# A change to a kernel

A Trainium2 kernel in raw Bass. Each change is traced through the code before it is run; then its result is given, and at the end why.

## The inputs

The reference program's inputs, by name, type and shape:

~~~text
x: float32 [8, 56, 128]
ctx_1024: float32 [8, 1500, 128]
g_xattn: float32 [1]
g_ffn: float32 [1]
L0_xattn_w_q: float32 [128, 1024]
L0_xattn_w_k: float32 [128, 1024]
L0_xattn_w_v: float32 [128, 1024]
L0_xattn_w_o: float32 [1024, 128]
L0_ffn_router_w: float32 [128, 14]
L0_ffn_rms_w: float32 [14, 128]
L0_ffn_w1: float32 [14, 128, 256]
L0_ffn_w2: float32 [14, 256, 128]
L0_ffn_rms_w_s: float32 [2, 128]
L0_ffn_w1_s: float32 [2, 128, 256]
L0_ffn_w2_s: float32 [2, 256, 128]
~~~

## The kernel

This version passes the check below. Parts that the changes do not touch are left out, as marked.

~~~python
from contextlib import ExitStack
import concourse.bass as bass
from concourse import mybir
FP32 = mybir.dt.float32
FP32R = mybir.dt.float32r
BF16 = mybir.dt.bfloat16
INT32 = mybir.dt.int32
ACT = mybir.ActivationFunctionType
ALU = mybir.AluOpType
AX = mybir.AxisListType
B, Q, D = 8, 56, 128
KEYS = 1500
HEADS, HEAD = 16, 64
INNER = HEADS * HEAD
ROUTED, SHARED, HIDDEN = 14, 2, 256
EXPERTS = ROUTED + SHARED
TOKENS = B * Q
P = 128
PAIRS = B // 2
ROWS = 2 * Q
SLOT = 64
BANK = 512
KC = 12
KP = KEYS // KC
CHUNKS = INNER // P
GROUPS = HEADS // 4
SCALE = HEAD ** -0.5
MASKED = -10000.0
LN_EPS = 1e-5
RMS_EPS = 1.1920929e-07
GATE_EPS = 1e-9
SCORE_LIMIT = 4900.0
CTX_COLS = KEYS * D // P
GUARD_LIMIT = SCORE_LIMIT ** 2 / (2 * SCALE ** 2 * D * P)
def head_of(group, i):
    return 8 * (group // 2) + 2 * i + group % 2
RING_JOBS = (
    [f"A{g}" for g in range(GROUPS)]
    + [f"K{s}" for s in range(8)] + ["xnT"] + [f"K{s}" for s in range(8, HEADS)]
    + [f"M{g}" for g in range(GROUPS)]
)
for _t in range(PAIRS):
    RING_JOBS += [f"P{_t}.{half}" for half in range(2)]
    RING_JOBS += [f"C{_t}.{bb}.{odd}" for bb in range(2) for odd in range(2)]
RING_BANKS = 4
WARM_PRODUCTS = 38
SPLIT_PRODUCTS = 10
LOOP_FROM = 4
UNROLL = 6
LOOP_STEPS = (EXPERTS - LOOP_FROM) // UNROLL
G_HEAD_STEPS = 4
G_BATCH_STEPS = 1 + HEADS * G_HEAD_STEPS
SPLIT_JOBS = [j for j in RING_JOBS if j[0] in "AP"]
ACT_JOBS = [j for j in RING_JOBS if j in SPLIT_JOBS or j[0] == "C"
            or (j != "xnT" and int(j.lstrip("KM")) % 2 == 0)]
DVE_JOBS = [j for j in RING_JOBS if j in SPLIT_JOBS or j not in ACT_JOBS]
STACK = SLOT + Q
def build(nc, A, out):
    ctx = ExitStack()
    with ctx:
        def sb(name, shape, dt=FP32):
            return ctx.enter_context(nc.sbuf_tensor(name, shape, dt))
        def pb(name, shape, dt=FP32):
            return ctx.enter_context(nc.psum_tensor(name, shape, dt))
        def sem(name):
            return ctx.enter_context(nc.semaphore(name))
        wkq_space = sb("wkq_space", [P, 2 * INNER])
        wkq = wkq_space[:, :].rearrange("p (n w c d) -> p n w c d", n=2, w=2, c=CHUNKS // 2)
        wvo = sb("wvo", [P, 2, CHUNKS, D])
        wvT, wo = wvo[:, 0, :, :], wvo[:, 1, :, :]
        A_hi = sb("A_hi", [P, HEADS, D], FP32R)
        A_lo = sb("A_lo", [P, HEADS, D], FP32R)
        M = wkq_space[:, :].rearrange("p (h d) -> p h d", h=HEADS)
# ... lines 74 to 76 left out
        xnT = sb("xnT", [P, B, SLOT])
# ... lines 78 to 91 left out
        hidden = [hidden_slots[:, s, :, :] for s in range(2)]
        square_junk = sb("square_junk", [P, CTX_COLS], BF16)
        ident = sb("ident", [P, P])
        mask_full = sb("mask_full", [P, Q])
        mask = sb("mask", [P, Q], FP32R)
        ident_r = sb("ident_r", [P, P], FP32R)
        causal_all = sb("causal_all", [Q, KC, 5])
        row_max = sb("row_max", [P, HEADS])
        row_sum = sb("row_sum", [P, HEADS])
# ... lines 101 to 111 left out
        guard_parts = sb("guard_parts", [P, GROUPS + B])
        guard_max = sb("guard_max", [P, 2])
        guard_pair = sb("guard_pair", [1, 2])
        guard_prod = sb("guard_prod", [1, 1])
        guard_ok = sb("guard_ok", [1, 1], INT32)
# ... lines 117 to 127 left out
        half = sb("half", [ROWS, PAIRS])
# ... lines 129 to 152 left out
        moe = h_rows
        def lay(space, at, rows, n):
            return space[0:rows, at:at + n]
        key_space = keyproj[:, :, :].rearrange("p h n -> p (h n)")
# ... lines 157 to 171 left out
        g_attn_dram = nc.dram_tensor("g_attn_dram", [TOKENS, D], FP32, kind="Internal").ap()
        ring = pb("ring", [P, RING_BANKS, BANK])
        score_ps = pb("score_ps", [P, 2, BANK])
        attn_ps = pb("attn_ps", [P, BANK])
        misc_ps = pb("misc_ps", [P, BANK])
        first_tiles = (PAIRS - 1) * ROWS
        h_parts = [(range(PAIRS - 1), slice(0, first_tiles), misc_ps),
                   ([PAIRS - 1], slice(first_tiles, TOKENS), attn_ps)]
        def logit_col(t):
            return first_tiles + t * ROUTED
# ... lines 182 to 202 left out
        S = {n: sem(n) for n in names}
        wkq_loaded = [sem(f"wkq_loaded{n}") for n in range(2)]
        ctx_loaded = [sem(f"ctx_loaded{n}") for n in range(B // 2)]
        def bank_of(job):
            return RING_JOBS.index(job) % RING_BANKS
        def evacuated(job):
            if job in DVE_JOBS:
                return S["dve_drained"], DVE_JOBS.index(job) + 1
            return S["act_drained"], ACT_JOBS.index(job) + 1
        def wait_bank_free(pe, job):
            n = RING_JOBS.index(job)
            if n >= RING_BANKS:
                pe.wait_ge(*evacuated(RING_JOBS[n - RING_BANKS]))
        def wait_filled(eng, job):
            eng.wait_ge(S["ring_filled"], RING_JOBS.index(job) + 1)
        def bank(job, cols=BANK, rows=P):
            return ring[0:rows, bank_of(job), 0:cols]
# ... lines 220 to 239 left out
        def _(sp):
            def context(n):
                batches = slice(2 * n, 2 * n + 2)
                sp.dma_start(ctx_all[:, batches, :],
                             A["ctx_1024"][batches, :, :].rearrange("b k d -> b (k d)")
                             .rearrange("b (p c) -> p b c", p=P)).then_inc(ctx_loaded[n], 16)
            for n in range(2):
                sp.dma_start(wkq[:, n, :, :, :], A["wkq"][:, n, :, :, :]).then_inc(wkq_loaded[n], 16)
            sp.dma_start(ctx_headT[:, :], A["ctx_headT"]).then_inc(S["ctx_headT_loaded"], 16)
            sp.dma_start(x_rows[:, :, :], A["x_rows"]).then_inc(S["x_loaded"], 16)
            sp.dma_start(columns[:, :], A["columns"]).then_inc(S["columns_loaded"], 16)
            sp.dma_start(ctx_head[:, :, :], A["ctx_head"]).then_inc(S["ctx_head_loaded"], 16)
            sp.dma_start(w1[:, 0:SHARED, :], A["w1_shared"]).then_inc(S["w1_shared_loaded"], 16)
            sp.dma_start(wvo[:, :, :, :], A["wvo"]).then_inc(S["wvo_loaded"], 16)
            for n in range(B // 2):
                context(n)
            sp.dma_start(w1[:, SHARED:EXPERTS, :], A["w1"]).then_inc(S["w1_loaded"], 16)
            sp.dma_start(w2[:, 0:SHARED, :, :], A["w2_shared"]).then_inc(S["w2_shared_loaded"], 16)
            sp.dma_start(w2[:, SHARED:EXPERTS, :, :], A["w2"]).then_inc(S["w2_loaded"], 16)
            out_rows = out.rearrange("b q d -> (b q) d").rearrange("(t p) d -> p t d", p=ROWS)
            for t in range(PAIRS):
                sp.wait_ge(S["result_ready"], t + 1)
                sp.dma_start(out_rows[:, t, :], moe[:, t, :]).then_inc(S["stored"], 16)
            sp.wait_ge(S["stored"], 16 * PAIRS)
        @block.gpsimd
        def _(pool):
            nc.gpsimd.memset(ident[:, :], 0.0).then_inc(S["ident_zero"], 1)
            nc.gpsimd.memset(minus_half[:, :], -0.5)
            pool.wait_ge(S["ident_zero"], 1)
            nc.gpsimd.affine_select(out=ident[:, :], in_=ident[:, :], compare_op=ALU.not_equal,
                                    fill=1.0, base=0, pattern=[[-1, P]], channel_multiplier=1)\
                .then_inc(S["ident_ready"], 1)
            nc.gpsimd.memset(mask_full[:, :], 0.0)
            nc.gpsimd.memset(causal_all[:, :, :], 0.0).then_inc(S["causal_zero"], 1)
            nc.gpsimd.memset(xnT[:, :, :], 0.0).then_inc(S["slots_zero"], 1)
            nc.gpsimd.memset(probs[:, :, :, :], 0.0).then_inc(S["probs_zero"], 1)
            pool.wait_ge(S["causal_zero"], 1)
            for s in range(2):
                rows = mask_full[s * SLOT:(s + 1) * SLOT, :]
                nc.gpsimd.affine_select(out=rows, in_=rows, compare_op=ALU.is_ge, fill=MASKED / SCALE,
                                        base=0, pattern=[[-1, Q]], channel_multiplier=1)\
                    .then_inc(S["causal_slots"], 1)
                pool.wait_ge(S["causal_slots"], s + 1)
            nc.gpsimd.affine_select(out=causal_all[:, :, :], in_=causal_all[:, :, :],
                                    compare_op=ALU.is_ge, fill=MASKED, base=0,
                                    pattern=[[-1, KC], [-KC, 5]], channel_multiplier=1)
            nc.gpsimd.tensor_copy(mask[:, :], mask_full[:, :])
            pool.wait_ge(S["ident_ready"], 1)
            nc.gpsimd.tensor_copy(ident_r[:, :], ident[:, :]).then_inc(S["causal_ready"], 1)
            nc.gpsimd.iota(rank[:, :, :], pattern=[[0, PAIRS], [-1, ROUTED]], base=ROUTED,
                           channel_multiplier=0, allow_small_or_imprecise_dtypes=True)
            nc.gpsimd.memset(half[:, :], 0.5).then_inc(S["moe_consts_ready"], 1)
            pool.wait_ge(S["moe_consts_ready"], 1)
            pool.wait_ge(S["ln1_var_ready"], 1)
            nc.gpsimd.tensor_tensor(ln_rstd[:, :], ln_var[:, :], minus_half[:, :], ALU.pow)\
                .then_inc(S["ln1_rstd_ready"], 1)
            def scale_w1(slot, e, weights, factors):
# ... lines 297 to 299 left out
                nc.gpsimd.tensor_tensor(w1_hi[slot][:, :], weights, scale, ALU.mult)\
                    .then_inc(S["w1_hi_ready"], 1)
                pool.wait_ge(S["w1_hi_ready"], e + 1)
                pool.wait_ge(S["w1_full_ready"], e + 1)
                nc.gpsimd.tensor_tensor(w1_lo[slot][:, :], w1_full[:, :],
                                        w1_hi[slot][:, :].bitcast(FP32), ALU.subtract)\
                    .then_inc(S["w1_scaled_ready"], 1)
            def scale_w1_static(e):
                if e:
                    pool.wait_ge(S["w1_scaled_ready"], e)
                scale_w1(e % 2, e, w1[:, e, :], rms_cols[:, e:e + 1])
            pool.wait_ge(S["xn_ready"], 1)
            pool.wait_ge(S["ctx_head_loaded"], 16)
            nc.gpsimd.tensor_copy(ctx_hi[:, :, :], ctx_head[:, :, :])\
                .then_inc(S["ctx_hi_ready"], 1)
# ... lines 315 to 328 left out
            nc.gpsimd.tensor_tensor(h_scale[:, 0:PAIRS - 1], h_base[:, 0:PAIRS - 1],
                                    minus_half[:, 0:PAIRS - 1], ALU.pow)\
                .then_inc(S["g_h_scale_ready"], 1)
            pool.wait_ge(S["ratio_square_ready"], 1)
            nc.gpsimd.tensor_tensor(ratio[:, :], ratio_square[:, :], half[:, :], ALU.pow)\
                .then_inc(S["ratio_ready"], 1)
            pool.wait_ge(S["w1_loaded"], 16)
            pool.wait_ge(S["hidden_filled"], 1)
            scale_w1_static(2)
            pool.wait_ge(S["hidden_filled"], 2)
            scale_w1_static(3)
            with pool.Fori(0, LOOP_STEPS) as i:
                for u in range(UNROLL):
                    e = i * UNROLL + (LOOP_FROM + u)
                    pool.wait_ge(S["hidden_filled"], e - 1)
                    pool.wait_ge(S["w1_scaled_ready"], e)
                    scale_w1((LOOP_FROM + u) % 2, e,
                             w1[:, bass.ds(e, 1), :].rearrange("p a f -> p (a f)"),
                             rms_cols[:, bass.ds(e, 1)])
        @block.tensor
        def _(pe):
            pe.wait_ge(S["warm_ready"], 1)
            def keep_warm(products, dst):
                for _n in range(products):
                    nc.tensor.matmul(dst, warm[:, :], warm[:, :], start=True, stop=True)
            keep_warm(WARM_PRODUCTS, misc_ps[:, 0:P])
            pe.wait_ge(S["ident_ready"], 1)
            for g in range(GROUPS):
                n = g // 2
                if g % 2 == 0:
                    pe.wait_ge(wkq_loaded[n], 16)
                wait_bank_free(pe, f"A{g}")
                r = HEAD * (g % 2)
                for i in range(4):
                    c = head_of(g, i) // 2 - 4 * n
                    last = nc.tensor.matmul(ring[:, bank_of(f"A{g}"), i * D:(i + 1) * D],
                                            wkq[r:r + HEAD, n, 0, c, :], wkq[r:r + HEAD, n, 1, c, :],
                                            start=True, stop=True)
                last.then_inc(S["ring_filled"], 1)
            def project_keys(s):
                job = f"K{s}"
                if s % 4 == 0:
                    pe.wait_ge(*evacuated(f"A{s // 4}"))
                if s == 0:
                    pe.wait_ge(S["ctx_headT_hi_ready"], 1)
                    pe.wait_ge(S["ctx_headT_lo_ready"], 1)
                wait_bank_free(pe, job)
                sums = ring[:, bank_of(job), 0:B * Q]
                nc.tensor.matmul(sums, A_hi[:, s, :], ctx_headT_hi[:, :], start=True, stop=False)
                nc.tensor.matmul(sums, A_hi[:, s, :], ctx_headT_lo[:, :], start=False, stop=False)
                nc.tensor.matmul(sums, A_lo[:, s, :], ctx_headT_hi[:, :], start=False, stop=True)\
                    .then_inc(S["ring_filled"], 1)
            for s in range(8):
                project_keys(s)
            pe.wait_ge(S["xn_ready"], 1)
            wait_bank_free(pe, "xnT")
            for t in range(PAIRS):
                last = nc.tensor.transpose(ring[:, bank_of("xnT"), t * ROWS:(t + 1) * ROWS],
                                           xn_rows[:, t, :], ident[0:ROWS, 0:ROWS])
            last.then_inc(S["ring_filled"], 1)
            def scores(t, half):
                if t:
                    pe.wait_ge(S["shifted_ready"], 2 * (t - 1) + half + 1)
                nc.tensor.matmul(score_ps[:, half, 0:8 * Q], ident_r[:, :],
                                 mask[:, :].unsqueeze(1).to_broadcast([P, 8, Q]),
                                 start=True, stop=False)
                for bb in range(2):
                    b = 2 * t + bb
                    last = nc.tensor.matmul(
                        score_ps[bb * SLOT:(bb + 1) * SLOT, half, 0:8 * Q],
                        xnT[:, b, :], keyproj[:, 8 * half:8 * half + 8, b * Q:(b + 1) * Q],
                        start=False, stop=True)
                last.then_inc(S["scores_ready"], 1)
            for s in range(8, 11):
                project_keys(s)
            pe.wait_ge(*evacuated("xnT"))
            pe.wait_ge(S["causal_ready"], 1)
            for s in (6, 7):
                pe.wait_ge(*evacuated(f"K{s}"))
            scores(0, 0)
            for s in range(11, HEADS):
                project_keys(s)
            def transpose_probs(t):
                for half in range(2):
                    pe.wait_ge(S["probs_ready"], 2 * t + half + 1)
                    job = f"P{t}.{half}"
                    wait_bank_free(pe, job)
                    for i in range(4):
                        h = 8 * half + 2 * i
                        last = nc.tensor.transpose(
                            ring[:, bank_of(job), i * P:(i + 1) * P],
                            probs[:, t % 2, h:h + 2, :].rearrange("p h s -> p (h s)"), ident[:, :])
                    last.then_inc(S["ring_filled"], 1)
            def mix_context(t, bb):
                cols = slice(bb * Q, (bb + 1) * Q)
                for n, (weights, moving) in enumerate(((ctx_hi, probs_hi), (ctx_lo, probs_hi),
                                                       (ctx_hi, probs_lo))):
                    for half in range(2):
                        if bb == 0 and n == 0:
                            pe.wait_ge(S["act_drained"], ACT_JOBS.index(f"P{t}.{half}") + 1)
                        if bb == 0 and n == 2:
                            pe.wait_ge(S["dve_drained"], DVE_JOBS.index(f"P{t}.{half}") + 1)
                    for odd in range(2):
                        job = f"C{t}.{bb}.{odd}"
                        if n == 0:
                            wait_bank_free(pe, job)
                        rows = slice(odd * SLOT, odd * SLOT + Q)
                        last = nc.tensor.matmul(ring[:, bank_of(job), 0:8 * Q],
                                                weights[rows, 2 * t + bb, :], moving[rows, :, cols],
                                                start=(n == 0), stop=(n == 2))
                        if n == 2:
                            last.then_inc(S["ring_filled"], 1)
            def attention_out(t):
                if t == 0:
                    pe.wait_ge(*evacuated("M3"))
                    pe.wait_ge(*evacuated("M2"))
                else:
                    pe.wait_ge(S["x1_ready"], t)
                for odd in range(2):
                    for bb in range(2):
                        pe.wait_ge(*evacuated(f"C{t}.{bb}.{odd}"))
                    for c in range(HEADS // 2):
                        s = 2 * c + odd
                        last = nc.tensor.matmul(attn_ps[0:ROWS, 0:D], mixT[:, s, :], M[:, s, :],
                                                start=(s == 0), stop=(s == HEADS - 1))
                last.then_inc(S["attn_done"], 1)
            def transpose_rows(part, filled):
                tiles, cols, sums = h_parts[part]
                for t in tiles:
                    last = nc.tensor.transpose(sums[:, t * ROWS:(t + 1) * ROWS], h_rows[:, t, :],
                                               ident[0:ROWS, 0:ROWS])
                last.then_inc(filled, 1)
            pe.wait_ge(S["wvo_loaded"], 16)
            for g in range(GROUPS):
                if g == 2:
                    for s in (14, 15):
                        pe.wait_ge(*evacuated(f"K{s}"))
                    scores(0, 1)
                wait_bank_free(pe, f"M{g}")
                r = HEAD * (g % 2)
                for i in range(4):
                    c = head_of(g, i) // 2
                    last = nc.tensor.matmul(ring[:, bank_of(f"M{g}"), i * D:(i + 1) * D],
                                            wvT[r:r + HEAD, c, :], wo[r:r + HEAD, c, :],
                                            start=True, stop=True)
                last.then_inc(S["ring_filled"], 1)
            for t in range(PAIRS):
                transpose_probs(t)
                if t == PAIRS - 1:
                    pe.wait_ge(S["guard_max_ready"], 1)
                    for k in range(2):
                        last = nc.tensor.transpose(misc_ps[0:1, k * P:(k + 1) * P],
                                                   guard_max[:, k:k + 1], ident[:, :])
                    last.then_inc(S["guard_rows_ready"], 1)
                    pe.wait_ge(S["shifted_ready"], 2 * PAIRS)
                    keep_warm(SPLIT_PRODUCTS, score_ps[:, 0, 0:P])
                if t == 0:
                    pe.wait_ge(S["ctx_lo_ready"], 1)
                if t + 1 < PAIRS:
                    scores(t + 1, 0)
                for bb in range(2):
                    mix_context(t, bb)
                if t + 1 < PAIRS:
                    scores(t + 1, 1)
                if t == PAIRS - 1:
                    pe.wait_ge(S["guard_ready"], 1)
                    ok = pe.value_load(guard_ok[0:1, 0:1], min_val=0, max_val=1)
                    pe.wait_ge(S["h_ready"], PAIRS - 1)
                    transpose_rows(0, S["hT_filled"])
                attention_out(t)
            with pe.If(ok < 1):
                with pe.Fori(0, B) as b:
                    pe.wait_ge(S["g_batch_ready"], b + 1)
                    pe.wait_ge(S["g_ctx_loaded"], (b + 1) * 16)
# ... lines 503 to 556 left out
            def output_tile(dst, slot, t, w2_chunk):
                for c in range(2):
                    last = nc.tensor.matmul(dst, hidden[slot][:, c, t * ROWS:(t + 1) * ROWS],
                                            w2_chunk(c), start=(c == 0), stop=(c == 1))
                return last
            def expert_output(place, slot, w2_chunk):
                for t in range(PAIRS):
                    last = output_tile(out_banks[place][0:ROWS, t * D:(t + 1) * D], slot, t, w2_chunk)
                last.then_inc(S["expert_done"], 1)
            def static_w2(e):
                return lambda c: w2[:, e, c, :]
# ... lines 568 to 608 left out
        def _(act):
            act.wait_ge(S["warm_ready"], 1)
            nc.scalar.activation(table_probe[:, :], warm[0:1, 0:1], ACT.Exp)\
                .then_inc(S["table_loaded"], 1)
            def evacuate_own(jobs):
                for job in jobs:
                    if job in ACT_JOBS:
                        dst, src = evacuation(job)
                        wait_filled(act, job)
                        nc.scalar.activation(dst[0], src, ACT.Copy).then_inc(S["act_drained"], 1)
            def square_sum(n, column, src):
                if n:
                    act.wait_ge(S["squares_done"], n)
                rows, cols = src.shape[0], src.shape[1]
                nc.scalar.activation(square_junk[0:rows, 0:cols], src, ACT.Square,
                                     accum_out=guard_parts[0:rows, column:column + 1])\
                    .then_inc(S["squares_done"], 1)
            def context_squares(batches):
                for b in batches:
                    act.wait_ge(ctx_loaded[b // 2], 16)
                    square_sum(GROUPS + b, GROUPS + b, ctx_all[:, b, :])
            def softmax_exp(t, half):
                p = probs[:, t % 2, 8 * half:8 * half + 8, 0:Q]
                act.wait_ge(S["shifted_ready"], 2 * t + half + 1)
                nc.scalar.activation(p, p, ACT.Exp, scale=SCALE).then_inc(S["exp_ready"], 1)
            evacuate_own(["A0"])
            act.wait_ge(S["ctx_headT_loaded"], 16)
            nc.scalar.activation(ctx_headT_hi[:, :], ctx_headT[:, :], ACT.Copy)\
                .then_inc(S["ctx_headT_hi_ready"], 1)
            evacuate_own(["A1", "A2", "A3", "K0"])
            for g in range(GROUPS):
                evacuate_own([f"K{2 * g + 2}"])
                act.wait_ge(*evacuated(f"A{g}"))
                square_sum(g, g, A_hi[:, 4 * g:4 * g + 4, :].rearrange("p h d -> p (h d)")
                           .bitcast(FP32))
            evacuate_own(["K10", "K12"])
            softmax_exp(0, 0)
            evacuate_own(["K14", "M0"])
            act.wait_ge(S["columns_loaded"], 16)
            act.wait_ge(S["table_loaded"], 1)
            nc.scalar.activation(tanh_col[:, :], gate_col[:, :], ACT.Tanh).then_inc(S["tanh_ready"], 1)
            evacuate_own(["M2"])
            softmax_exp(0, 1)
            context_squares([0, 1])
            for t in range(PAIRS):
                evacuate_own([f"P{t}.{half}" for half in range(2)])
                evacuate_own([f"C{t}.{bb}.{odd}" for bb in range(2) for odd in range(2)])
                for half in range(2):
                    if t + 1 < PAIRS:
                        softmax_exp(t + 1, half)
                context_squares([[2, 3], [4, 5], [6, 7], []][t])
            def round_rows(part, filled, ready):
                _tiles, cols, sums = h_parts[part]
                act.wait_ge(filled, part + 1)
                nc.scalar.activation(hT_hi[:, cols], sums[:, cols], ACT.Copy).then_inc(ready, 1)
            round_rows(0, S["hT_filled"], S["hT_hi_ready"])
            act.wait_ge(S["guard_ready"], 1)
            ok = act.value_load(guard_ok[0:1, 0:1], min_val=0, max_val=1)
            with act.If(ok < 1):
# ... lines 668 to 703 left out
            def copy_rows(part):
                _tiles, cols, sums = h_parts[part]
                act.wait_ge(S["hT_ready"], part + 1)
                nc.scalar.activation(hT[:, cols], sums[:, cols], ACT.Copy)\
                    .then_inc(S["hT_full_ready"], 1)
# ... lines 709 to 715 left out
            def silu(slot):
                nc.scalar.activation(hidden[slot], ring[:, 2 * slot:2 * slot + 2, 0:TOKENS],
                                     ACT.Silu).then_inc(S["hidden_ready"], 1)
# ... lines 719 to 734 left out
        def _(dve):
            steps = [0]
            def then_wait(instruction):
                steps[0] += 1
                instruction.then_inc(S["vector_steps"], 1)
                dve.wait_ge(S["vector_steps"], steps[0])
            def evacuate_own(jobs):
                for job in jobs:
                    if job in DVE_JOBS:
                        dst, src = evacuation(job)
                        if job in SPLIT_JOBS:
                            dve.wait_ge(S["act_drained"], ACT_JOBS.index(job) + 1)
                            nc.vector.tensor_tensor(dst[1], src, dst[0].bitcast(FP32), ALU.subtract)\
                                .then_inc(S["dve_drained"], 1)
                        else:
                            wait_filled(dve, job)
                            nc.vector.tensor_copy(dst[0], src).then_inc(S["dve_drained"], 1)
            def moments(rows):
                for t in range(PAIRS):
                    last = nc.vector.bn_stats(ln_stats[:, t, :], rows[:, t, :])
                then_wait(last)
                for t in range(PAIRS):
                    last = nc.vector.bn_aggr(ln_mv[:, t, :], ln_stats[:, t, :])
                then_wait(last)
            nc.vector.memset(warm[:, :], 0.0).then_inc(S["warm_ready"], 1)
            evacuate_own(["A0"])
            dve.wait_ge(S["ctx_headT_hi_ready"], 1)
            nc.vector.tensor_tensor(ctx_headT_lo[:, :], ctx_headT[:, :],
                                    ctx_headT_hi[:, :].bitcast(FP32), ALU.subtract)\
                .then_inc(S["ctx_headT_lo_ready"], 1)
            evacuate_own(["A1"])
            dve.wait_ge(S["x_loaded"], 16)
            moments(x_rows)
            nc.vector.tensor_scalar(ln_var[:, :], ln_mv[:, :, 1], LN_EPS, None, ALU.add)\
                .then_inc(S["ln1_var_ready"], 1)
            evacuate_own(["A2", "A3", "K1"])
            dve.wait_ge(S["ln1_rstd_ready"], 1)
            for t in range(PAIRS):
                last = nc.vector.tensor_scalar(xn_rows[:, t, :], x_rows[:, t, :], ln_mv[:, t, 0:1],
# ... lines 774 to 777 left out
            def half_heads(half):
                return slice(8 * half, 8 * half + 8)
            def per_head(column, half):
                return column[:, half_heads(half)].unsqueeze(2).to_broadcast([P, 8, Q])
            def softmax_shift(t, halves=(0, 1)):
                sums = [score_ps[:, half, 0:8 * Q].rearrange("p (h k) -> p h k", h=8)
                        for half in range(2)]
                for half in halves:
                    dve.wait_ge(S["scores_ready"], 2 * t + half + 1)
                    last = nc.vector.tensor_reduce(row_max[:, half_heads(half)], sums[half], AX.X,
                                                   ALU.max)
                then_wait(last)
                if t >= 2:
                    dve.wait_ge(S["ring_filled"], RING_JOBS.index(f"P{t - 2}.1") + 1)
                for half in halves:
                    nc.vector.tensor_tensor(probs[:, t % 2, half_heads(half), 0:Q], sums[half],
                                            per_head(row_max, half), ALU.subtract)\
                        .then_inc(S["shifted_ready"], 1)
            def softmax_normalise(t, halves=(0, 1)):
                for half in halves:
                    dve.wait_ge(S["exp_ready"], 2 * t + half + 1)
                    last = nc.vector.tensor_reduce(row_sum[:, half_heads(half)],
                                                   probs[:, t % 2, half_heads(half), 0:Q], AX.X, ALU.add)
                then_wait(last)
                heads = slice(8 * halves[0], 8 * halves[-1] + 8)
                then_wait(nc.vector.reciprocal(row_inv[:, heads], row_sum[:, heads]))
                for half in halves:
                    p = probs[:, t % 2, half_heads(half), 0:Q]
                    nc.vector.tensor_tensor(p, p, per_head(row_inv, half), ALU.mult)\
                        .then_inc(S["probs_ready"], 1)
            def first_residual(t):
                dve.wait_ge(S["attn_done"], t + 1)
                nc.vector.scalar_tensor_tensor(out=x1[:, t, :], in0=attn_ps[0:ROWS, 0:D],
                                               scalar=tanh_col[0:ROWS, 0:1], in1=x_rows[:, t, :],
                                               op0=ALU.mult, op1=ALU.add)\
                    .then_inc(S["x1_ready"], 1)
            def second_moments(tiles, after_step=then_wait):
                for t in tiles:
                    last = nc.vector.bn_stats(ln_stats[:, t, :], x1[:, t, :])
# ... lines 817 to 823 left out
            def normalised(t):
                return nc.vector.tensor_scalar(h_rows[:, t, :], x1[:, t, :], ln_mv[:, t, 0:1],
                                               h_scale[:, t:t + 1], ALU.subtract, ALU.mult)
            def subtract_hi(part, hi_ready, ready):
                _tiles, cols, sums = h_parts[part]
                dve.wait_ge(hi_ready, part + 1)
                nc.vector.tensor_tensor(hT_lo[:, cols], sums[:, cols], hT_hi[:, cols].bitcast(FP32),
                                        ALU.subtract).then_inc(ready, 1)
            evacuate_own(["K3", "K5", "K7", "xnT", "K9"])
            softmax_shift(0, [0])
            evacuate_own(["K11", "K13", "K15"])
            softmax_normalise(0, [0])
            evacuate_own(["M1"])
            softmax_shift(0, [1])
            evacuate_own(["M3"])
            softmax_normalise(0, [1])
            dve.wait_ge(S["tanh_ready"], 1)
            nc.vector.tensor_copy(gates[:, 0:SHARED, :], tanh_col[0:ROWS, 1:2].unsqueeze(2)
                                  .to_broadcast([ROWS, SHARED, PAIRS]))
            for t in range(PAIRS):
                if t == PAIRS - 1:
                    dve.wait_ge(S["squares_done"], GROUPS + B)
                    nc.vector.tensor_reduce(guard_max[:, 0:1], guard_parts[:, 0:GROUPS], AX.X, ALU.max)
                    nc.vector.tensor_reduce(guard_max[:, 1:2], guard_parts[:, GROUPS:GROUPS + B],
                                            AX.X, ALU.max).then_inc(S["guard_max_ready"], 1)
                evacuate_own([f"P{t}.{half}" for half in range(2)])
                if t == PAIRS - 1:
                    dve.wait_ge(S["guard_rows_ready"], 1)
                    then_wait(nc.vector.tensor_reduce(
                        guard_pair[:, :], misc_ps[0:1, 0:2 * P].rearrange("p (k n) -> p k n", k=2),
                        AX.X, ALU.max))
                    then_wait(nc.vector.tensor_tensor(guard_prod[:, :], guard_pair[:, 0:1],
                                                      guard_pair[:, 1:2], ALU.mult))
                    nc.vector.tensor_scalar(guard_ok[:, :], guard_prod[:, :], GUARD_LIMIT, None,
                                            ALU.is_lt).then_inc(S["guard_ready"], 1)
                if t + 1 < PAIRS:
                    softmax_shift(t + 1, [0])
                    softmax_shift(t + 1, [1])
# ... lines 862 to 864 left out
                    dve.wait_ge(S["h_scale_ready"], t)
                    normalised(t - 1).then_inc(S["h_ready"], 1)
                if t == PAIRS - 1:
                    dve.wait_ge(S["guard_ready"], 1)
                    ok = dve.value_load(guard_ok[0:1, 0:1], min_val=0, max_val=1)
                    subtract_hi(0, S["hT_hi_ready"], S["hT_ready"])
                first_residual(t)
# ... lines 872 to 922 left out
                def g_then_wait(instruction):
                    g_steps[0] += 1
                    instruction.then_inc(S["g_moment_steps"], 1)
                    dve.wait_ge(S["g_moment_steps"], g_steps[0])
# ... lines 927 to 942 left out
            def wide(col):
                return col[:, :].unsqueeze(2).to_broadcast([ROWS, PAIRS, ROUTED])
# ... lines 945 to 950 left out
            def static_gate(e):
                return lambda t: gates[:, e, t:t + 1]
# ... lines 953 to 1016 left out
    def by_head(w):
        return w.reshape(D, CHUNKS, P).transpose(2, 1, 0)
    def by_chunk(w):
        return w.reshape(CHUNKS, P, D).transpose(1, 0, 2)
    def by_expert(w1):
        return w1.transpose(1, 0, 2)
    def by_expert_chunk(w2):
        return w2.reshape(-1, 2, P, D).transpose(2, 0, 1, 3)
    i = {name: np.asarray(a) for name, a in inputs.items()}
    head = i["ctx_1024"][:, :Q, :]
    rows = head.transpose(1, 0, 2)
# ... lines 1028 to 1043 left out
def kernel(**inputs):
# ... lines 1045 to 1050 left out
    for name, a in layouts(inputs).items():
        a = _np.ascontiguousarray(a)
        arrays[f"in_{name}_dram"] = a
        args[name] = nc.dram_tensor(f"in_{name}_dram", a.shape, _mybir.dt.from_np(a.dtype),
                                    kind="ExternalInput").ap()
    out = nc.dram_tensor("out_0_dram", (B, Q, D), _mybir.dt.float32, kind="ExternalOutput").ap()
# ... lines 1057 to 1060 left out
~~~

## The check

Each version is built for the chip and then run in the instruction-level simulator with its race detector on. The run must end, and the outputs must be finite and agree with the reference within bounds. A version can fail by a data race, a semaphore race, a deadlock, NaN or inf, wrong values, a read of memory that it has not written, or a refusal by the build. The simulator fills memory that was never written with NaN and refuses most reads of bytes that still belong to an earlier tile. The race detector takes semaphore waits and drains, with what follows from them, as order. Queue order serves between TensorE's matmuls and transposes, except in the row-tile case below; on another engine it does not order a compute instruction's write after an earlier compute instruction's read, whatever the distance. It also counts as data races, when nothing orders them, two engines on one PSUM bank and 32-partition quadrant, reads included; two matmuls from different row tiles of one tiling mode into one bank and quadrant; and two Pool instructions in which different Q7 cores both read or both write the same 16 partitions, the cores being counted from each operand's start partition. A wait on an engine's compute instruction covers its earlier compute instructions. Most reads of SBUF or PSUM bytes last written under another tensor's name are refused, padding included.

## Change 1, to the kernel above

~~~diff
--- before.py
+++ after.py
@@ -29,14 +29,15 @@
 LN_EPS = 1e-5
 RMS_EPS = 1.1920929e-07
 GATE_EPS = 1e-9
+MASK_FACTOR = 25.0
 SCORE_LIMIT = 4900.0
 CTX_COLS = KEYS * D // P
 GUARD_LIMIT = SCORE_LIMIT ** 2 / (2 * SCALE ** 2 * D * P)
 def head_of(group, i):
     return 8 * (group // 2) + 2 * i + group % 2
 RING_JOBS = (
-    [f"A{g}" for g in range(GROUPS)]
-    + [f"K{s}" for s in range(8)] + ["xnT"] + [f"K{s}" for s in range(8, HEADS)]
+    ["A0", "A1"] + [f"K{s}" for s in range(4)] + ["A2", "A3"]
+    + [f"K{s}" for s in range(4, 8)] + ["xnT"] + [f"K{s}" for s in range(8, HEADS)]
     + [f"M{g}" for g in range(GROUPS)]
 )
 for _t in range(PAIRS):
@@ -44,7 +45,8 @@
     RING_JOBS += [f"C{_t}.{bb}.{odd}" for bb in range(2) for odd in range(2)]
 RING_BANKS = 4
 WARM_PRODUCTS = 38
-SPLIT_PRODUCTS = 10
+SPLIT_PRODUCTS = 12
+FOLD_PRODUCTS = 10
 LOOP_FROM = 4
 UNROLL = 6
 LOOP_STEPS = (EXPERTS - LOOP_FROM) // UNROLL
@@ -52,7 +54,7 @@
 G_BATCH_STEPS = 1 + HEADS * G_HEAD_STEPS
 SPLIT_JOBS = [j for j in RING_JOBS if j[0] in "AP"]
 ACT_JOBS = [j for j in RING_JOBS if j in SPLIT_JOBS or j[0] == "C"
-            or (j != "xnT" and int(j.lstrip("KM")) % 2 == 0)]
+            or j == "K15" or (j != "xnT" and int(j.lstrip("KM")) % 2 == 0)]
 DVE_JOBS = [j for j in RING_JOBS if j in SPLIT_JOBS or j not in ACT_JOBS]
 STACK = SLOT + Q
 def build(nc, A, out):
@@ -92,9 +94,8 @@
         hidden = [hidden_slots[:, s, :, :] for s in range(2)]
         square_junk = sb("square_junk", [P, CTX_COLS], BF16)
         ident = sb("ident", [P, P])
-        mask_full = sb("mask_full", [P, Q])
-        mask = sb("mask", [P, Q], FP32R)
-        ident_r = sb("ident_r", [P, P], FP32R)
+        mask = sb("mask", [P, Q], BF16)
+        ident_mask = sb("ident_mask", [P, P], BF16)
         causal_all = sb("causal_all", [Q, KC, 5])
         row_max = sb("row_max", [P, HEADS])
         row_sum = sb("row_sum", [P, HEADS])
@@ -174,6 +175,7 @@
         score_ps = pb("score_ps", [P, 2, BANK])
         attn_ps = pb("attn_ps", [P, BANK])
         misc_ps = pb("misc_ps", [P, BANK])
+        guard_rows = score_ps[0:1, 1, 0:2 * P]
         first_tiles = (PAIRS - 1) * ROWS
         h_parts = [(range(PAIRS - 1), slice(0, first_tiles), misc_ps),
                    ([PAIRS - 1], slice(first_tiles, TOKENS), attn_ps)]
@@ -243,9 +245,9 @@
                 sp.dma_start(ctx_all[:, batches, :],
                              A["ctx_1024"][batches, :, :].rearrange("b k d -> b (k d)")
                              .rearrange("b (p c) -> p b c", p=P)).then_inc(ctx_loaded[n], 16)
-            for n in range(2):
-                sp.dma_start(wkq[:, n, :, :, :], A["wkq"][:, n, :, :, :]).then_inc(wkq_loaded[n], 16)
+            sp.dma_start(wkq[:, 0, :, :, :], A["wkq"][:, 0, :, :, :]).then_inc(wkq_loaded[0], 16)
             sp.dma_start(ctx_headT[:, :], A["ctx_headT"]).then_inc(S["ctx_headT_loaded"], 16)
+            sp.dma_start(wkq[:, 1, :, :, :], A["wkq"][:, 1, :, :, :]).then_inc(wkq_loaded[1], 16)
             sp.dma_start(x_rows[:, :, :], A["x_rows"]).then_inc(S["x_loaded"], 16)
             sp.dma_start(columns[:, :], A["columns"]).then_inc(S["columns_loaded"], 16)
             sp.dma_start(ctx_head[:, :, :], A["ctx_head"]).then_inc(S["ctx_head_loaded"], 16)
@@ -269,23 +271,25 @@
             nc.gpsimd.affine_select(out=ident[:, :], in_=ident[:, :], compare_op=ALU.not_equal,
                                     fill=1.0, base=0, pattern=[[-1, P]], channel_multiplier=1)\
                 .then_inc(S["ident_ready"], 1)
-            nc.gpsimd.memset(mask_full[:, :], 0.0)
+            nc.gpsimd.memset(mask[:, :], 0.0)
+            nc.gpsimd.memset(ident_mask[:, :], 0.0)
             nc.gpsimd.memset(causal_all[:, :, :], 0.0).then_inc(S["causal_zero"], 1)
             nc.gpsimd.memset(xnT[:, :, :], 0.0).then_inc(S["slots_zero"], 1)
             nc.gpsimd.memset(probs[:, :, :, :], 0.0).then_inc(S["probs_zero"], 1)
             pool.wait_ge(S["causal_zero"], 1)
             for s in range(2):
-                rows = mask_full[s * SLOT:(s + 1) * SLOT, :]
-                nc.gpsimd.affine_select(out=rows, in_=rows, compare_op=ALU.is_ge, fill=MASKED / SCALE,
+                rows = mask[s * SLOT:(s + 1) * SLOT, :]
+                nc.gpsimd.affine_select(out=rows, in_=rows, compare_op=ALU.is_ge, fill=MASKED / SCALE / MASK_FACTOR,
                                         base=0, pattern=[[-1, Q]], channel_multiplier=1)\
                     .then_inc(S["causal_slots"], 1)
                 pool.wait_ge(S["causal_slots"], s + 1)
             nc.gpsimd.affine_select(out=causal_all[:, :, :], in_=causal_all[:, :, :],
                                     compare_op=ALU.is_ge, fill=MASKED, base=0,
                                     pattern=[[-1, KC], [-KC, 5]], channel_multiplier=1)
-            nc.gpsimd.tensor_copy(mask[:, :], mask_full[:, :])
-            pool.wait_ge(S["ident_ready"], 1)
-            nc.gpsimd.tensor_copy(ident_r[:, :], ident[:, :]).then_inc(S["causal_ready"], 1)
+            nc.gpsimd.affine_select(out=ident_mask[:, :], in_=ident_mask[:, :],
+                                    compare_op=ALU.not_equal, fill=MASK_FACTOR, base=0,
+                                    pattern=[[-1, P]], channel_multiplier=1)\
+                .then_inc(S["causal_ready"], 1)
             nc.gpsimd.iota(rank[:, :, :], pattern=[[0, PAIRS], [-1, ROUTED]], base=ROUTED,
                            channel_multiplier=0, allow_small_or_imprecise_dtypes=True)
             nc.gpsimd.memset(half[:, :], 0.5).then_inc(S["moe_consts_ready"], 1)
@@ -353,18 +357,28 @@
                     nc.tensor.matmul(dst, warm[:, :], warm[:, :], start=True, stop=True)
             keep_warm(WARM_PRODUCTS, misc_ps[:, 0:P])
             pe.wait_ge(S["ident_ready"], 1)
-            for g in range(GROUPS):
-                n = g // 2
-                if g % 2 == 0:
-                    pe.wait_ge(wkq_loaded[n], 16)
-                wait_bank_free(pe, f"A{g}")
-                r = HEAD * (g % 2)
+            def fold(n, kind, left, right):
+                groups = (2 * n, 2 * n + 1)
+                for g in groups:
+                    wait_bank_free(pe, f"{kind}{g}")
                 for i in range(4):
-                    c = head_of(g, i) // 2 - 4 * n
-                    last = nc.tensor.matmul(ring[:, bank_of(f"A{g}"), i * D:(i + 1) * D],
-                                            wkq[r:r + HEAD, n, 0, c, :], wkq[r:r + HEAD, n, 1, c, :],
-                                            start=True, stop=True)
-                last.then_inc(S["ring_filled"], 1)
+                    for g in groups:
+                        rows = slice(HEAD * (g % 2), HEAD * (g % 2) + HEAD)
+                        c = head_of(g, i) // 2
+                        last = nc.tensor.matmul(ring[:, bank_of(f"{kind}{g}"), i * D:(i + 1) * D],
+                                                left(rows, c), right(rows, c), start=True, stop=True)
+                        if i == 3:
+                            last.then_inc(S["ring_filled"], 1)
+            def fold_keys(n):
+                pe.wait_ge(wkq_loaded[n], 16)
+                fold(n, "A", lambda rows, c: wkq[rows, n, 0, c - 4 * n, :],
+                     lambda rows, c: wkq[rows, n, 1, c - 4 * n, :])
+            def fold_values(n):
+                if n == 0:
+                    pe.wait_ge(S["wvo_loaded"], 16)
+                fold(n, "M", lambda rows, c: wvT[rows, c, :], lambda rows, c: wo[rows, c, :])
+            fold_keys(0)
+            keep_warm(FOLD_PRODUCTS, misc_ps[:, 0:P])
             def project_keys(s):
                 job = f"K{s}"
                 if s % 4 == 0:
@@ -378,7 +392,10 @@
                 nc.tensor.matmul(sums, A_hi[:, s, :], ctx_headT_lo[:, :], start=False, stop=False)
                 nc.tensor.matmul(sums, A_lo[:, s, :], ctx_headT_hi[:, :], start=False, stop=True)\
                     .then_inc(S["ring_filled"], 1)
-            for s in range(8):
+            for s in range(4):
+                project_keys(s)
+            fold_keys(1)
+            for s in range(4, 8):
                 project_keys(s)
             pe.wait_ge(S["xn_ready"], 1)
             wait_bank_free(pe, "xnT")
@@ -389,9 +406,11 @@
             def scores(t, half):
                 if t:
                     pe.wait_ge(S["shifted_ready"], 2 * (t - 1) + half + 1)
-                nc.tensor.matmul(score_ps[:, half, 0:8 * Q], ident_r[:, :],
-                                 mask[:, :].unsqueeze(1).to_broadcast([P, 8, Q]),
-                                 start=True, stop=False)
+                for bb in range(2):
+                    nc.tensor.matmul(score_ps[bb * SLOT:(bb + 1) * SLOT, half, 0:8 * Q],
+                                     ident_mask[:, bb * SLOT:(bb + 1) * SLOT],
+                                     mask[:, :].unsqueeze(1).to_broadcast([P, 8, Q]),
+                                     start=True, stop=False)
                 for bb in range(2):
                     b = 2 * t + bb
                     last = nc.tensor.matmul(
@@ -399,14 +418,14 @@
                         xnT[:, b, :], keyproj[:, 8 * half:8 * half + 8, b * Q:(b + 1) * Q],
                         start=False, stop=True)
                 last.then_inc(S["scores_ready"], 1)
-            for s in range(8, 11):
+            for s in range(8, 10):
                 project_keys(s)
             pe.wait_ge(*evacuated("xnT"))
             pe.wait_ge(S["causal_ready"], 1)
             for s in (6, 7):
                 pe.wait_ge(*evacuated(f"K{s}"))
             scores(0, 0)
-            for s in range(11, HEADS):
+            for s in range(10, HEADS):
                 project_keys(s)
             def transpose_probs(t):
                 for half in range(2):
@@ -458,44 +477,37 @@
                     last = nc.tensor.transpose(sums[:, t * ROWS:(t + 1) * ROWS], h_rows[:, t, :],
                                                ident[0:ROWS, 0:ROWS])
                 last.then_inc(filled, 1)
-            pe.wait_ge(S["wvo_loaded"], 16)
-            for g in range(GROUPS):
-                if g == 2:
-                    for s in (14, 15):
-                        pe.wait_ge(*evacuated(f"K{s}"))
-                    scores(0, 1)
-                wait_bank_free(pe, f"M{g}")
-                r = HEAD * (g % 2)
-                for i in range(4):
-                    c = head_of(g, i) // 2
-                    last = nc.tensor.matmul(ring[:, bank_of(f"M{g}"), i * D:(i + 1) * D],
-                                            wvT[r:r + HEAD, c, :], wo[r:r + HEAD, c, :],
-                                            start=True, stop=True)
-                last.then_inc(S["ring_filled"], 1)
+            fold_values(0)
+            for s in (13, 15):
+                pe.wait_ge(*evacuated(f"K{s}"))
+            scores(0, 1)
+            fold_values(1)
+            scores(1, 0)
             for t in range(PAIRS):
                 transpose_probs(t)
                 if t == PAIRS - 1:
-                    pe.wait_ge(S["guard_max_ready"], 1)
-                    for k in range(2):
-                        last = nc.tensor.transpose(misc_ps[0:1, k * P:(k + 1) * P],
-                                                   guard_max[:, k:k + 1], ident[:, :])
-                    last.then_inc(S["guard_rows_ready"], 1)
                     pe.wait_ge(S["shifted_ready"], 2 * PAIRS)
                     keep_warm(SPLIT_PRODUCTS, score_ps[:, 0, 0:P])
                 if t == 0:
                     pe.wait_ge(S["ctx_lo_ready"], 1)
-                if t + 1 < PAIRS:
+                if 0 < t < PAIRS - 1:
                     scores(t + 1, 0)
                 for bb in range(2):
                     mix_context(t, bb)
+                    if t == PAIRS - 1 and bb == 0:
+                        pe.wait_ge(S["guard_max_ready"], 1)
+                        for k in range(2):
+                            last = nc.tensor.transpose(guard_rows[:, k * P:(k + 1) * P],
+                                                       guard_max[:, k:k + 1], ident[:, :])
+                        last.then_inc(S["guard_rows_ready"], 1)
                 if t + 1 < PAIRS:
                     scores(t + 1, 1)
                 if t == PAIRS - 1:
-                    pe.wait_ge(S["guard_ready"], 1)
-                    ok = pe.value_load(guard_ok[0:1, 0:1], min_val=0, max_val=1)
                     pe.wait_ge(S["h_ready"], PAIRS - 1)
                     transpose_rows(0, S["hT_filled"])
                 attention_out(t)
+            pe.wait_ge(S["guard_ready"], 1)
+            ok = pe.value_load(guard_ok[0:1, 0:1], min_val=0, max_val=1)
             with pe.If(ok < 1):
                 with pe.Fori(0, B) as b:
                     pe.wait_ge(S["g_batch_ready"], b + 1)
@@ -631,32 +643,31 @@
                 p = probs[:, t % 2, 8 * half:8 * half + 8, 0:Q]
                 act.wait_ge(S["shifted_ready"], 2 * t + half + 1)
                 nc.scalar.activation(p, p, ACT.Exp, scale=SCALE).then_inc(S["exp_ready"], 1)
-            evacuate_own(["A0"])
             act.wait_ge(S["ctx_headT_loaded"], 16)
             nc.scalar.activation(ctx_headT_hi[:, :], ctx_headT[:, :], ACT.Copy)\
                 .then_inc(S["ctx_headT_hi_ready"], 1)
-            evacuate_own(["A1", "A2", "A3", "K0"])
+            evacuate_own(["A0", "A1", "K0", "K2", "A2", "A3"])
             for g in range(GROUPS):
-                evacuate_own([f"K{2 * g + 2}"])
+                evacuate_own([f"K{2 * g + 4}"])
                 act.wait_ge(*evacuated(f"A{g}"))
                 square_sum(g, g, A_hi[:, 4 * g:4 * g + 4, :].rearrange("p h d -> p (h d)")
                            .bitcast(FP32))
-            evacuate_own(["K10", "K12"])
-            softmax_exp(0, 0)
-            evacuate_own(["K14", "M0"])
             act.wait_ge(S["columns_loaded"], 16)
             act.wait_ge(S["table_loaded"], 1)
             nc.scalar.activation(tanh_col[:, :], gate_col[:, :], ACT.Tanh).then_inc(S["tanh_ready"], 1)
+            evacuate_own(["K12"])
+            softmax_exp(0, 0)
+            evacuate_own(["K14", "K15", "M0"])
+            context_squares([0])
+            softmax_exp(0, 1)
             evacuate_own(["M2"])
-            softmax_exp(0, 1)
-            context_squares([0, 1])
             for t in range(PAIRS):
                 evacuate_own([f"P{t}.{half}" for half in range(2)])
                 evacuate_own([f"C{t}.{bb}.{odd}" for bb in range(2) for odd in range(2)])
                 for half in range(2):
                     if t + 1 < PAIRS:
                         softmax_exp(t + 1, half)
-                context_squares([[2, 3], [4, 5], [6, 7], []][t])
+                context_squares([[1, 2], [3, 4], [5, 6, 7], []][t])
             def round_rows(part, filled, ready):
                 _tiles, cols, sums = h_parts[part]
                 act.wait_ge(filled, part + 1)
@@ -757,17 +768,16 @@
                     last = nc.vector.bn_aggr(ln_mv[:, t, :], ln_stats[:, t, :])
                 then_wait(last)
             nc.vector.memset(warm[:, :], 0.0).then_inc(S["warm_ready"], 1)
-            evacuate_own(["A0"])
             dve.wait_ge(S["ctx_headT_hi_ready"], 1)
             nc.vector.tensor_tensor(ctx_headT_lo[:, :], ctx_headT[:, :],
                                     ctx_headT_hi[:, :].bitcast(FP32), ALU.subtract)\
                 .then_inc(S["ctx_headT_lo_ready"], 1)
-            evacuate_own(["A1"])
+            evacuate_own(["A0", "A1"])
             dve.wait_ge(S["x_loaded"], 16)
             moments(x_rows)
             nc.vector.tensor_scalar(ln_var[:, :], ln_mv[:, :, 1], LN_EPS, None, ALU.add)\
                 .then_inc(S["ln1_var_ready"], 1)
-            evacuate_own(["A2", "A3", "K1"])
+            evacuate_own(["K1", "K3"])
             dve.wait_ge(S["ln1_rstd_ready"], 1)
             for t in range(PAIRS):
                 last = nc.vector.tensor_scalar(xn_rows[:, t, :], x_rows[:, t, :], ln_mv[:, t, 0:1],
@@ -829,33 +839,19 @@
                 dve.wait_ge(hi_ready, part + 1)
                 nc.vector.tensor_tensor(hT_lo[:, cols], sums[:, cols], hT_hi[:, cols].bitcast(FP32),
                                         ALU.subtract).then_inc(ready, 1)
-            evacuate_own(["K3", "K5", "K7", "xnT", "K9"])
+            evacuate_own(["A2", "A3", "K5", "K7", "xnT", "K9"])
             softmax_shift(0, [0])
-            evacuate_own(["K11", "K13", "K15"])
+            evacuate_own(["K11", "K13"])
             softmax_normalise(0, [0])
+            softmax_shift(0, [1])
             evacuate_own(["M1"])
-            softmax_shift(0, [1])
+            softmax_normalise(0, [1])
             evacuate_own(["M3"])
-            softmax_normalise(0, [1])
             dve.wait_ge(S["tanh_ready"], 1)
             nc.vector.tensor_copy(gates[:, 0:SHARED, :], tanh_col[0:ROWS, 1:2].unsqueeze(2)
                                   .to_broadcast([ROWS, SHARED, PAIRS]))
             for t in range(PAIRS):
-                if t == PAIRS - 1:
-                    dve.wait_ge(S["squares_done"], GROUPS + B)
-                    nc.vector.tensor_reduce(guard_max[:, 0:1], guard_parts[:, 0:GROUPS], AX.X, ALU.max)
-                    nc.vector.tensor_reduce(guard_max[:, 1:2], guard_parts[:, GROUPS:GROUPS + B],
-                                            AX.X, ALU.max).then_inc(S["guard_max_ready"], 1)
                 evacuate_own([f"P{t}.{half}" for half in range(2)])
-                if t == PAIRS - 1:
-                    dve.wait_ge(S["guard_rows_ready"], 1)
-                    then_wait(nc.vector.tensor_reduce(
-                        guard_pair[:, :], misc_ps[0:1, 0:2 * P].rearrange("p (k n) -> p k n", k=2),
-                        AX.X, ALU.max))
-                    then_wait(nc.vector.tensor_tensor(guard_prod[:, :], guard_pair[:, 0:1],
-                                                      guard_pair[:, 1:2], ALU.mult))
-                    nc.vector.tensor_scalar(guard_ok[:, :], guard_prod[:, :], GUARD_LIMIT, None,
-                                            ALU.is_lt).then_inc(S["guard_ready"], 1)
                 if t + 1 < PAIRS:
                     softmax_shift(t + 1, [0])
                     softmax_shift(t + 1, [1])
@@ -865,6 +861,18 @@
                     dve.wait_ge(S["h_scale_ready"], t)
                     normalised(t - 1).then_inc(S["h_ready"], 1)
                 if t == PAIRS - 1:
+                    dve.wait_ge(S["squares_done"], GROUPS + B)
+                    nc.vector.tensor_reduce(guard_max[:, 0:1], guard_parts[:, 0:GROUPS], AX.X, ALU.max)
+                    nc.vector.tensor_reduce(guard_max[:, 1:2], guard_parts[:, GROUPS:GROUPS + B],
+                                            AX.X, ALU.max).then_inc(S["guard_max_ready"], 1)
+                    dve.wait_ge(S["guard_rows_ready"], 1)
+                    then_wait(nc.vector.tensor_reduce(
+                        guard_pair[:, :], guard_rows.rearrange("p (k n) -> p k n", k=2),
+                        AX.X, ALU.max))
+                    then_wait(nc.vector.tensor_tensor(guard_prod[:, :], guard_pair[:, 0:1],
+                                                      guard_pair[:, 1:2], ALU.mult))
+                    nc.vector.tensor_scalar(guard_ok[:, :], guard_prod[:, :], GUARD_LIMIT, None,
+                                            ALU.is_lt).then_inc(S["guard_ready"], 1)
                     dve.wait_ge(S["guard_ready"], 1)
                     ok = dve.value_load(guard_ok[0:1, 0:1], min_val=0, max_val=1)
                     subtract_hi(0, S["hT_hi_ready"], S["hT_ready"])
~~~

### Trace

1. Hunks in order.
- Constants: MASK_FACTOR is added, RING_JOBS is reordered, SPLIT_PRODUCTS becomes 12 and FOLD_PRODUCTS is 10. K15 joins ACT_JOBS.
- Tensors: `mask` becomes BF16, `ident_mask` is new, and `mask_full` and `ident_r` go. `guard_rows` names score_ps bank 1, row 0.
- SP: ctx_headT is loaded between the wkq halves.
- Pool: the mask and ident_mask are built directly, and the ident_ready wait is gone.
- PE: `fold` interleaves two row halves. The keys, scores and guard transposes move, and value_load is later.
- ACT: evacuations, tanh and squares are reordered.
- DVE: evacuations are reordered, and the guard block moves from around the P3 evacuation to after `normalised(t - 1)`.

2. Ring indices: A0 0, A1 1, K0-K3 2-5, A2 6, A3 7, K4-K7 8-11, xnT 12, K8-K15 13-20, M0-M3 21-24, P0 25-26, C0 27-30, and P3.0 43.
- ACT_JOBS: A0 A1 K0 K2 A2 A3 K4 K6 K8 K10 K12 K14 K15 M0 M2. ACT issues A0 A1 K0 K2 A2 A3, then K4 K6 K8 K10 from `2 * g + 4`, then K12, K14 K15 M0, and M2. These are equal.
- DVE_JOBS: A0 A1 K1 K3 A2 A3 K5 K7 xnT K9 K11 K13 M1 M3. The issue order is equal.
- Every `evacuated` count names its own job.

3. Does the early PE order deadlock?
- K2 needs A0 and K3 needs A1. `fold_keys(1)` needs K0 (ACT 3) and K1 (DVE 3). K6 and K7 need A2 and A3.
- DVE reaches A2 after xn, which needs only the Pool rstd. Pool needs ln1_var, issued after A1.
- scores(0,0) follows K9, and DVE evacuates K9 before shifting. PE issues K10 only afterwards. ACT waits for K10, tanh and K12 before exp(0,0), and PE can issue K12 because K8 is drained.
- K15 needs K11, drained after the shift.
- M0/M1 need K12/K13, both free. scores(0,1) needs K13 (DVE 12) and K15 (ACT 13), whose counts cover K8-K14. M2/M3 need K14/K15.
- No cycle appears.

4. Do the folds collide? At i=0 to 3, A0 uses rows 0-63 into bank 0 and A1 uses rows 64-127 into bank 1. The pairs A2/A3, M0/M1 and M2/M3 use banks 2/3, 1/2 and 3/0. Within one fold, two row tiles never write one bank. The Trainium skill's tensor engine page says matmuls complete in program order, so ring_filled rises for the even group and then the odd one. K0-K3 read slots 0-3 (A0), K4-K7 read slots 4-7 (A1), and the `s % 4` waits cover both.

5. Is the mask right? MASKED / 0.125 / 25 = -3200, which is 25 x 128 and exact in bf16, as is 25. The product is -80000, as before. Each mask matmul has 64 output columns on partitions 0-63 or 64-127. The PSUM page puts first_mm clearing at bank x written quadrants, so the bb=1 start leaves bb=0 alone. BF16 operands are paired with each other, and a broadcast moving operand has 448 columns.

6. Pool neighbours. The memset of `ident_mask` precedes the causal_zero increment, so that wait covers it. The mask select at partition 64 comes after causal_slots 1, which also covers the xnT and probs memsets. The causal_ready increment on the last select covers the mask. PE itself waits ident_ready, so the removed wait has no reader left behind.

7. scores(1,0) now precedes P0. It waits shifted_ready 1, the subtract that last read score bank 0. The scores_ready order is (0,0), (0,1), (1,0), (1,1), and for t=1 and 2 the guard `0 < t < PAIRS - 1` issues (2,0) and (3,0). The counts 3, 4, 5 and onward match.

8. Guard at t=3. PE waits shifted_ready 8 before the warm products, so score bank 1 has no pending reader when the transposes come. keep_warm uses bank 0. DVE reads guard_rows after guard_rows_ready. DVE needs squares_done 12, and ACT issues batches [0], [1,2], [3,4], [5,6,7] with no gap. mix_context(3,0) needs P3 drained, which DVE does before the guard. transpose_rows(0) writes misc_ps, no longer read by the guard, and needs h_ready 3, incremented before the guard. No cycle. Later uses of score_ps come after PE's guard_ready wait.

9. Which waits left with the removed DVE block? Two `then_wait` calls and the guard_rows_ready wait stood between the P3 evacuation and the rest of trip t=3. `second_moments` starts with `bn_stats(ln_stats[:, t, :], x1[:, t, :])` and no wait in front. Who orders x1[:,2,:]?
- t=1: softmax_shift(2) runs `then_wait` after first_residual(0). Ordered.
- t=2: softmax_shift(3) does the same after first_residual(1). Ordered.
- t=3: `t + 1 < PAIRS` is false, so no shift. Previously the guard's then_waits, whose increments follow first_residual(2), came right after the P3 evacuation. Now they come after `normalised(t - 1)`.

10. Can the P3 evacuation supply it? It waits act_drained for P3.0/P3.1. ACT waits ring_filled. PE's transposes wait probs_ready 7 and 8, from a normalise whose inputs do not depend on x1, and bank waits on C2 evacuations. PE's last x1_ready wait by then is 2, inside attention_out(2), and the wait for 3 is in attention_out(3). No chain leads back to first_residual(2).

11. The h_scale_ready 3 wait stands after the moments, since it needs their variance. Lines 862 to 864 and part of second_moments are left out, as is the code right after first_residual, so an x1_ready wait could sit there. The printed head of second_moments has none, and the three missing lines must hold at least the condition.

12. Does DVE queue order do? The Trainium skill's vector page says the DRAIN does not make a same-engine read after write safe. It also says one intervening DVE op removed the measured staleness. That is a measurement, not a semaphore, while the detector counts waits and drains as order.

13. DVE write-after-read elsewhere: row_max half 0 is rewritten by shift(1) after several then_waits, and row_max half 1 after normalise(0,[1]). Both are ordered.

14. Weighing: banks, counts, mask values and deadlock all close. The open item is x1[:,2,:], written by first_residual(2) and read by bn_stats, with no wait between them in the printed lines. The forecast is a data race there, tempered by the left-out lines.

Verdict before the run: it fails with a data race (chance of passing: 42 in 100).

### Result

The version passed the check. It also gave the right result on a Trainium2 chip.

## Why change 1 passed

A near version deadlocked:

~~~text
DeadlockException: Deadlock detected!
simulate(): machine quiescent with 44 timeline(s) still parked — deadlock:
  core 0 I-1262: parked on SemWait { wait: SyncWait { sync_type: semaphore, id: 119, ant_name: Some("ring_filled"), wait_mode: sem_ge_imm, wait_value: Some(46), wait_reg: None }, receive_overhead_ns: 8 }
  core 0 I-135: parked on SemWait { wait: SyncWait { sync_type: semaphore, id: 142, ant_name: Some("h_base_ready"), wait_mode: sem_ge_imm, wait_value: Some(4), wait_reg: None }, receive_overhead_ns: 35 }
[cut]
~~~

From that version to this one (the hunks that bear on the fault; 2 others are left out):

~~~diff
--- before.py
+++ after.py
@@ -486,9 +487,4 @@
                 transpose_probs(t)
                 if t == PAIRS - 1:
-                    pe.wait_ge(S["guard_max_ready"], 1)
-                    for k in range(2):
-                        last = nc.tensor.transpose(misc_ps[0:1, k * P:(k + 1) * P],
-                                                   guard_max[:, k:k + 1], ident[:, :])
-                    last.then_inc(S["guard_rows_ready"], 1)
                     pe.wait_ge(S["shifted_ready"], 2 * PAIRS)
                     keep_warm(SPLIT_PRODUCTS, score_ps[:, 0, 0:P])
@@ -499,12 +495,18 @@
                 for bb in range(2):
                     mix_context(t, bb)
+                    if t == PAIRS - 1 and bb == 0:
+                        pe.wait_ge(S["guard_max_ready"], 1)
+                        for k in range(2):
+                            last = nc.tensor.transpose(guard_rows[:, k * P:(k + 1) * P],
+                                                       guard_max[:, k:k + 1], ident[:, :])
+                        last.then_inc(S["guard_rows_ready"], 1)
                 if t + 1 < PAIRS:
                     scores(t + 1, 1)
                 if t == PAIRS - 1:
-                    pe.wait_ge(S["guard_ready"], 1)
-                    ok = pe.value_load(guard_ok[0:1, 0:1], min_val=0, max_val=1)
                     pe.wait_ge(S["h_ready"], PAIRS - 1)
                     transpose_rows(0, S["hT_filled"])
                 attention_out(t)
+            pe.wait_ge(S["guard_ready"], 1)
+            ok = pe.value_load(guard_ok[0:1, 0:1], min_val=0, max_val=1)
             with pe.If(ok < 1):
                 with pe.Fori(0, B) as b:
@@ -666,5 +668,5 @@
                     if t + 1 < PAIRS:
                         softmax_exp(t + 1, half)
-                context_squares([[1, 2], [3, 4], [5, 6], [7]][t])
+                context_squares([[1, 2], [3, 4], [5, 6, 7], []][t])
             def round_rows(part, filled, ready):
                 _tiles, cols, sums = h_parts[part]
@@ -850,19 +852,5 @@
                                   .to_broadcast([ROWS, SHARED, PAIRS]))
             for t in range(PAIRS):
-                if t == PAIRS - 1:
-                    dve.wait_ge(S["squares_done"], GROUPS + B)
-                    nc.vector.tensor_reduce(guard_max[:, 0:1], guard_parts[:, 0:GROUPS], AX.X, ALU.max)
-                    nc.vector.tensor_reduce(guard_max[:, 1:2], guard_parts[:, GROUPS:GROUPS + B],
-                                            AX.X, ALU.max).then_inc(S["guard_max_ready"], 1)
                 evacuate_own([f"P{t}.{half}" for half in range(2)])
-                if t == PAIRS - 1:
-                    dve.wait_ge(S["guard_rows_ready"], 1)
-                    then_wait(nc.vector.tensor_reduce(
-                        guard_pair[:, :], misc_ps[0:1, 0:2 * P].rearrange("p (k n) -> p k n", k=2),
-                        AX.X, ALU.max))
-                    then_wait(nc.vector.tensor_tensor(guard_prod[:, :], guard_pair[:, 0:1],
-                                                      guard_pair[:, 1:2], ALU.mult))
-                    nc.vector.tensor_scalar(guard_ok[:, :], guard_prod[:, :], GUARD_LIMIT, None,
-                                            ALU.is_lt).then_inc(S["guard_ready"], 1)
                 if t + 1 < PAIRS:
                     softmax_shift(t + 1, [0])
@@ -874,4 +862,16 @@
                     normalised(t - 1).then_inc(S["h_ready"], 1)
                 if t == PAIRS - 1:
+                    dve.wait_ge(S["squares_done"], GROUPS + B)
+                    nc.vector.tensor_reduce(guard_max[:, 0:1], guard_parts[:, 0:GROUPS], AX.X, ALU.max)
+                    nc.vector.tensor_reduce(guard_max[:, 1:2], guard_parts[:, GROUPS:GROUPS + B],
+                                            AX.X, ALU.max).then_inc(S["guard_max_ready"], 1)
+                    dve.wait_ge(S["guard_rows_ready"], 1)
+                    then_wait(nc.vector.tensor_reduce(
+                        guard_pair[:, :], guard_rows.rearrange("p (k n) -> p k n", k=2),
+                        AX.X, ALU.max))
+                    then_wait(nc.vector.tensor_tensor(guard_prod[:, :], guard_pair[:, 0:1],
+                                                      guard_pair[:, 1:2], ALU.mult))
+                    nc.vector.tensor_scalar(guard_ok[:, :], guard_prod[:, :], GUARD_LIMIT, None,
+                                            ALU.is_lt).then_inc(S["guard_ready"], 1)
                     dve.wait_ge(S["guard_ready"], 1)
                     ok = dve.value_load(guard_ok[0:1, 0:1], min_val=0, max_val=1)
~~~

The easiest place to break is the guard's loop across three engines in the last trip.

DVE waits `squares_done` for `GROUPS + B` = 12 before it raises `guard_max_ready`. PE waits for that before it issues `mix_context(3, 1)`. ACT must evacuate all four C3 jobs before anything later in its trip t = 3. The line that keeps this right is `context_squares([[1, 2], [3, 4], [5, 6, 7], []][t])`: batch 7 is squared in trip 2, so the count reaches 4 + 8 = 12 before ACT waits for any C3 bank.

The near version had `[5, 6], [7]`. ACT then squared batch 7 only after the C3 evacuations, and PE held back every C3 product behind `guard_max_ready`. P3.0, P3.1 and C3.0.0 have indices 43, 44 and 45, so the parked `ring_filled` wait for 46 is the C3.0.0 evacuation, on ACT. The `h_base_ready` wait is likely a follower.

By the code, moving the guard transposes behind `mix_context(3, 0)` would not have sufficed, since C3.1.0 would still wait for PE (not run). Moving batch 7 alone would break this cycle (not run). The rule comes from the code: each engine meets its waits in program order.

The trace in hindsight. Step 14 went wrong, and step 10's reason was thin. Step 14 treated the absence of a visible wait as a race. Step 10 ruled out the P3 chain because the inputs of the normalise do not depend on x1. A wait on an engine's compute instruction covers its earlier compute instructions, whatever they compute: if the call of `softmax_normalise` for t = 3, which is not printed, stands after `first_residual(2)`, its waits and `probs_ready` order that write too. Step 11 records that the lines right before the `h_scale_ready` wait, and part of `second_moments`, are left out and may wait on `x1_ready`.

The printed code shows neither that wait nor its absence. The pass under the race detector shows only that some order exists. So the printed code supported no finding, and the forecast should have stayed with the closed steps.

Step 8 met the real risk but closed it thinly, with "ACT issues batches [0], [1,2], [3,4], [5,6,7] with no gap". It never asked whether batch 7 comes before the wait for C3.1.0, which is what decides between a pass and a deadlock. The order in the ACT loop, `evacuate_own` of the C jobs before `context_squares`, shows it. The ring indices and job counts in steps 2 to 4 recount correctly.

To carry over. When a guard or reduction moves within a pipelined loop, find the trip in which its last input is produced, and check that the producing engine does not first wait for work that the guard's consumer holds back. A wait missing only from lines that are left out is no finding.
